# Repartition of the eight PSUM banks in the attention phase: a third buffer for the row-maximum products, one bank for the attention-value accumulators, and a separately scheduled copy-out per head group

A Trainium2 kernel in raw Bass, reviewed for correctness before it was run.

## The reference

~~~python
import numpy as np
import jax
import jax.numpy as jnp
def _softmax(x, axis=-1):
    return jax.nn.softmax(x, axis=axis)
def _gelu(x):
    return jax.nn.gelu(x, approximate=True)
def _silu(x):
    return jax.nn.silu(x)
def _sigmoid(x):
    return jax.nn.sigmoid(x)
def _layernorm(x, axis=-1, eps=1e-05):
    m = jnp.mean(x, axis=axis, keepdims=True)
    v = jnp.var(x, axis=axis, keepdims=True)
    return (x - m) / jnp.sqrt(v + eps)
def _scatter_add(tgt, idx, src, axis=0):
    return tgt.at[idx].add(src)
def _segment_sum(src, seg, n):
    return jax.ops.segment_sum(src, seg, n)
kernel_name = 'mk_flamingo_gated_d1_seqx_r8_948102'
def setup_inputs(seed: int=0):
    np.random.seed(seed)
    _w = jnp.asarray
    def _rec_inputs():
        import jax
        import jax.numpy as jnp
        _rk = jax.random.key(seed)
        x = -0.0002928 + 1 * jax.random.normal(jax.random.fold_in(_rk, 1), (16, 256, 128), jnp.float32)
        _lenS = 256 - jax.random.randint(jax.random.fold_in(_rk, 7), (16,), 0, max(1, 256 // 4) + 1, jnp.int32)
        _lenS2 = 1601 - jax.random.randint(jax.random.fold_in(_rk, 8), (16,), 0, max(1, 1601 // 4) + 1, jnp.int32)
        _ctx_1024P = jax.random.normal(jax.random.fold_in(_rk, 11), (16, 16, 128), jnp.float32)
        _ctx_1024c = jax.random.dirichlet(jax.random.fold_in(_rk, 511), 0.3 * jnp.ones((16,), jnp.float32), (16, 1601))
        _ctx_1024t = jnp.einsum('bsk,bkd->bsd', _ctx_1024c, _ctx_1024P)
        _ctx_1024t = _ctx_1024t * jax.lax.rsqrt(jnp.mean(jnp.square(_ctx_1024t)) + 1e-12) * 0.953939
        ctx_1024 = -1.39393e-06 + 0.999914 * (_ctx_1024t + 0.3 * jax.random.normal(jax.random.fold_in(_rk, 611), (16, 1601, 128), jnp.float32))
        _g = jax.random.normal(jax.random.fold_in(_rk, 9001), (2, 1), jnp.float32)
        _g = jnp.sign(_g) * jnp.maximum(jnp.abs(_g), 1.0) + (_g == 0) * 1.0
        g_xattn = _g[0]
        g_ffn = _g[1]
        return (x, ctx_1024, g_xattn, g_ffn)
    x, ctx_1024, g_xattn, g_ffn = _rec_inputs()
    def _L0_xattn_setup():
        import jax, jax.numpy as jnp
        import numpy as np
        SCALE = 0.125
        key = jax.random.key(seed)
        ks = jax.random.split(key, 7)
        B, N, Dq, Dkv, H = (2, 256, 128, 128, 16)
        Dh = Dq // H
        return {'q': jax.random.normal(ks[0], (B, N, Dq), dtype=jnp.float32), 'k': jax.random.normal(ks[1], (B, N, Dkv), dtype=jnp.float32), 'v': jax.random.normal(ks[2], (B, N, Dkv), dtype=jnp.float32), 'Wq': jax.random.normal(ks[3], (H, Dq, Dh), dtype=jnp.float32) * 0.02, 'Wk': jax.random.normal(ks[4], (H, Dkv, Dh), dtype=jnp.float32) * 0.02, 'Wv': jax.random.normal(ks[5], (H, Dkv, Dh), dtype=jnp.float32) * 0.02, 'Wo': jax.random.normal(ks[6], (Dq, Dq), dtype=jnp.float32) * 0.02}
    _L0_xattn_all = _L0_xattn_setup()
    _L0_xattn_in = {k: v for k, v in _L0_xattn_all.items() if k in ('Wq', 'Wk', 'Wv', 'Wo')}
    del _L0_xattn_all
    def _L0_ffn_setup():
        import jax, jax.numpy as jnp
        import numpy as np
        N_EMBD = 128
        NUM_EXPERTS = 8
        TOP_K = 2
        def new_gelu(x):
            c = jnp.sqrt(2.0 / jnp.pi).astype(x.dtype)
            return 0.5 * x * (1.0 + jnp.tanh(c * (x + 0.044715 * x ** 3)))
        key = jax.random.key(seed)
        ks = jax.random.split(key, 6)
        C, E, H = (N_EMBD, NUM_EXPERTS, 4 * N_EMBD)
        x = jax.random.normal(ks[0], (4, 256, C), dtype=jnp.float32)
        router_w = 0.02 * jax.random.normal(ks[1], (E, C), dtype=jnp.float32)
        w1 = 0.02 * jax.random.normal(ks[2], (E, H, C), dtype=jnp.float32)
        b1 = jnp.zeros((E, H), dtype=jnp.float32)
        w2 = 0.02 * jax.random.normal(ks[3], (E, C, H), dtype=jnp.float32)
        b2 = jnp.zeros((E, C), dtype=jnp.float32)
        return {'x': x, 'router_w': router_w, 'w1': w1, 'b1': b1, 'w2': w2, 'b2': b2}
    _L0_ffn_all = _L0_ffn_setup()
    _L0_ffn_in = {k: v for k, v in _L0_ffn_all.items() if k in ('router_w', 'w1', 'b1', 'w2', 'b2')}
    del _L0_ffn_all
    return {'x': x, 'ctx_1024': ctx_1024, 'g_xattn': g_xattn, 'g_ffn': g_ffn, 'L0_xattn_Wq': _L0_xattn_in['Wq'], 'L0_xattn_Wk': _L0_xattn_in['Wk'], 'L0_xattn_Wv': _L0_xattn_in['Wv'], 'L0_xattn_Wo': _L0_xattn_in['Wo'], 'L0_ffn_router_w': _L0_ffn_in['router_w'], 'L0_ffn_w1': _L0_ffn_in['w1'], 'L0_ffn_b1': _L0_ffn_in['b1'], 'L0_ffn_w2': _L0_ffn_in['w2'], 'L0_ffn_b2': _L0_ffn_in['b2']}
def reference(x, ctx_1024, g_xattn, g_ffn, L0_xattn_Wq, L0_xattn_Wk, L0_xattn_Wv, L0_xattn_Wo, L0_ffn_router_w, L0_ffn_w1, L0_ffn_b1, L0_ffn_w2, L0_ffn_b2):
    import jax
    import jax.numpy as jnp
    def _L0_xattn_ref(q, k, v, Wq, Wk, Wv, Wo):
        import jax, jax.numpy as jnp
        import numpy as np
        SCALE = 0.125
        qh = jnp.einsum('bnd,hde->bhne', q, Wq)
        kh = jnp.einsum('bmd,hde->bhme', k, Wk)
        vh = jnp.einsum('bmd,hde->bhme', v, Wv)
        scores = jnp.einsum('bhne,bhme->bhnm', qh, kh) * SCALE
        att = jax.nn.softmax(scores, axis=-1)
        out_h = jnp.einsum('bhnm,bhme->bhne', att, vh)
        B, H, N, Dh = out_h.shape
        concat = out_h.transpose(0, 2, 1, 3).reshape(B, N, H * Dh)
        return jnp.einsum('bnd,od->bno', concat, Wo)
    def _L0_ffn_ref(x, router_w, w1, b1, w2, b2):
        import jax, jax.numpy as jnp
        import numpy as np
        N_EMBD = 128
        NUM_EXPERTS = 8
        TOP_K = 2
        def new_gelu(x):
            c = jnp.sqrt(2.0 / jnp.pi).astype(x.dtype)
            return 0.5 * x * (1.0 + jnp.tanh(c * (x + 0.044715 * x ** 3)))
        B, T, C = x.shape
        E = router_w.shape[0]
        x_flat = x.reshape(B * T, C)
        router_logits = x_flat @ router_w.T
        router_probs = jax.nn.softmax(router_logits, axis=-1)
        top_k_probs, top_k_idx = jax.lax.top_k(router_probs, TOP_K)
        top_k_probs = top_k_probs / (top_k_probs.sum(axis=-1, keepdims=True) + 1e-08)
        cw = (jax.nn.one_hot(top_k_idx, E, dtype=x.dtype) * top_k_probs[..., None]).sum(axis=1)
        output = jnp.zeros_like(x_flat)
        for e in range(E):
            h = new_gelu(x_flat @ w1[e].T + b1[e])
            out_e = h @ w2[e].T + b2[e]
            output = output + cw[:, e:e + 1] * out_e
        return output.reshape(B, T, C)
    x = x + jnp.tanh(g_xattn[0]) * _L0_xattn_ref(_layernorm(x, axis=-1), ctx_1024, ctx_1024, L0_xattn_Wq, L0_xattn_Wk, L0_xattn_Wv, L0_xattn_Wo)
    x = x + jnp.tanh(g_ffn[0]) * _L0_ffn_ref(_layernorm(x, axis=-1), L0_ffn_router_w, L0_ffn_w1, L0_ffn_b1, L0_ffn_w2, L0_ffn_b2)
    return x
_drawn_inputs = setup_inputs
def setup_inputs(seed=0):
    import zlib
    import numpy as np
    out = dict(_drawn_inputs(seed))
    spreads = {'L0_ffn_b1': (0.0, 0.491), 'L0_ffn_b2': (0.0, 0.1)}
    factors = {'ctx_1024': 2.91, 'L0_xattn_Wq': 8.0, 'L0_xattn_Wk': 8.0}
    for name, (base, spread) in spreads.items():
        noise = np.random.default_rng([zlib.crc32(name.encode()), seed]).standard_normal(out[name].shape)
        drawn = base * np.exp(spread * noise) if base else spread * noise
        out[name] = jnp.asarray(drawn.astype(out[name].dtype))
    for name, factor in factors.items():
        out[name] = (out[name] * factor).astype(out[name].dtype)
    return out
~~~

## The kernel before

This version passed the check below.

Parts that the change does not touch are left out, as marked.

~~~python
import math
from contextlib import ExitStack
import concourse.bass as bass
import numpy as np
from concourse import mybir
F32 = mybir.dt.float32
F32R = mybir.dt.float32r
I32 = mybir.dt.int32
ALU = mybir.AluOpType
ACT = mybir.ActivationFunctionType
AX = mybir.AxisListType
B, N, D = 16, 256, 128
M = 1601
H, DH = 16, 8
NE, HID = 8, 512
P = 128
SCALE = 0.125
LN_EPS = 1e-5
TOPK_EPS = 1e-8
NT = N // P
TILES = B * NT
HG = 4
NG = H // HG
KT = -(-M // P)
UNITS = NG * KT
WIN = 402
WSTART = [0, 400, 800, M - WIN]
NW = len(WSTART)
KCH = [(0, 401), (401, 400), (801, 400), (1201, 400)]
VCH = [(0, 4), (4, 4), (8, 4), (12, 1)]
VC = DH + 1
VW = VC * (H - 1) + 32
PARTS = 3
MAXROW = PARTS * HG * DH
SCORE_ROWS = MAXROW + 2
LAG = 3
AHEAD = KT + 5
ST_BUFS = 3
PT_BUFS = 8
BLK = 512
NBLK = B * N // BLK
BT = BLK // P
HC = HID // P
CHUNKS = NBLK * NE * HC
RING = 4
HLAG = 3
CWB = 3
K_PART, Q_PART = (0, 1, 0), (0, 0, 1)
GUESS = float(0x5F3759DF)
NEWTON = 3
PACK_AT = (15, 23, 28, 36)
def key_rows(kt):
    return min(P, M - kt * P)
def schedule():
    ev = []
    n_max = HG * NT * NW
    def maxima(v, part):
        G, kt = divmod(v, KT)
        if G >= B * NG:
            return
        lo, hi = kt * n_max // KT, (kt + 1) * n_max // KT
        cut = [lo, lo + 1, min(lo + 2, hi), hi]
        ev.extend(("MX", G, m) for m in range(cut[part], cut[part + 1]))
        if kt == KT - 1 and part == 2:
            ev.append(("MF", G))
    ev += [("N", "X", 0)] + [("K", 0, c) for c in range(len(KCH))] + [("X", 0), ("Q", 0)]
    ev += [("PK", 0, 0), ("PK", 0, 1)]
    ev += [("V", 0, c) for c in range(len(VCH))]
    for v in range(AHEAD):
        for part in range(3):
            maxima(v, part)
        if v == KT + 1:
            ev += [("MT", 0), ("PK", 0, 2), ("PK", 0, 3)]
    for u in range(B * UNITS):
        b, r = divmod(u, UNITS)
        g, kt = divmod(r, KT)
        ev.append(("S", u, 0))
        maxima(u + AHEAD, 0)
        ev.append(("S", u, 1))
        maxima(u + AHEAD, 1)
        if u % 2 and u >= LAG:
            ev += [("PV", u - LAG), ("PV", u - LAG + 1)]
        maxima(u + AHEAD, 2)
        if kt == 9 and b * NG + g + 1 < B * NG:
            ev.append(("MT", b * NG + g + 1))
        if b + 1 < B:
            ev += [e for at, e in ((0, ("N", "X", b + 1)), (3, ("X", b + 1)), (6, ("Q", b + 1)), (30, ("V", b + 1, 0)),
                                   (32, ("V", b + 1, 1)), (34, ("V", b + 1, 2)),
                                   (37, ("V", b + 1, 3))) if at == r]
            if 11 <= r < 11 + len(KCH):
                ev.append(("K", b + 1, r - 11))
            if r in PACK_AT:
                ev.append(("PK", b + 1, PACK_AT.index(r)))
        if b > 0:
            ev += [e for at, e in ((4, ("F1", b - 1, 0)), (5, ("F1", b - 1, 1)),
                                   (7, ("F2", b - 1)), (10, ("F3", b - 1)), (14, ("N", "L", b - 1)),
                                   (18, ("L", b - 1)),
                                   (20, ("R", b - 1))) if at == r]
    b = B - 1
    ev += [("PV", B * UNITS - n) for n in range(LAG - 1, 0, -1)]
    ev += [("F1", b, 0), ("F1", b, 1), ("F2", b), ("F3", b), ("N", "L", b), ("L", b), ("R", b)]
    return ev
MISC = ("X", "Q", "K", "V", "MT", "F1", "F2", "F3", "L", "R")
def build(nc, x, ctxT, gates, wq, wk, wv, woT, rwT, w1T, b1T, w2T, b2T, ident, ehots, out):
    events = schedule()
    misc_no = {}
    for e in events:
        if e[0] in MISC:
            misc_no[e] = len(misc_no)
    norms = [e[1:] for e in events if e[0] == "N"]
    norm_no = {e: i for i, e in enumerate(norms)}
    ctx = ExitStack()
    with ctx:
        def sb(name, shape, dt=F32):
            return ctx.enter_context(nc.sbuf_tensor(name, shape, dt))
        def sem(name):
            return ctx.enter_context(nc.semaphore(name))
# ... lines 118 to 124 left out
        xn2T = sb("xn2T", [P, B * N])
        kpack = sb("kpack", [P, 2, NG, M], F32R)
        khl = sb("khl", [P, 2, M], F32R)
        qmask = sb("qmask", [P, 2, NG, HG, N], F32R)
        qhl = sb("qhl", [P, 2, N], F32R)
        arena = sb("arena", [P, 2 * M + 2 * KT * VW + PT_BUFS * BLK])
        ctx_f, vaug_f, pt_f = carve(arena, [2 * M, 2 * KT * VW, PT_BUFS * BLK])
        ctx_sb = ctx_f.rearrange("p (k m) -> p k m", k=2)
        vaug = vaug_f.rearrange("p (k t w) -> p k t w", k=2, t=KT)
        pt = pt_f.rearrange("p (k n) -> p k n", k=PT_BUFS)
        hf, cwb, yt, acc, eq_f, oh_f = carve(
            arena, [RING * BLK, CWB * BLK, 2 * BLK, 2 * BLK, TILES * NE, TILES * NE])
        hf, cwb, yt, acc = (v.rearrange("p (k n) -> p k n", n=BLK) for v in (hf, cwb, yt, acc))
        eq, oh1 = (v.rearrange("p (t e) -> p t e", e=NE) for v in (eq_f, oh_f))
        w1h, w1l, w2h, cwhl_f = carve(kpack[:, :, :, :].rearrange("p a g m -> p (a g m)"),
                                      [NE * HID] * 3 + [TILES * 2 * NE])
        cwhl = cwhl_f.rearrange("p (t s e) -> p t s e", s=2, e=NE)
        w2l, hh, hl = carve(qmask[:, :, :, :, :].rearrange("p a g j n -> p (a g j n)"),
                            [NE * HID, RING * BLK, RING * BLK])
        hh, hl = (v.rearrange("p (k n) -> p k n", n=BLK) for v in (hh, hl))
        xh, xl, cwT = carve(khl[:, :, :].rearrange("p s m -> p (s m)"), [2 * BLK] * 3)
        xh, xl, cwT = (v.rearrange("p (k n) -> p k n", n=BLK) for v in (xh, xl, cwT))
        wq_sb, wk_sb, wv_sb, wo_sb = (sb(n, [P, D]) for n in ("wq_sb", "wk_sb", "wv_sb", "wo_sb"))
        id_sb = sb("id_sb", [P, P])
# ... lines 149 to 155 left out
        xnT = sb("xnT", [P, N])
        pv_sb = sb("pv_sb", [P, 2, BLK])
        conc = sb("conc", [P, NT, NG, HG, DH])
        concT = sb("concT", [P, N])
        rden = sb("rden", [P, NT * H // 2])
        mx = sb("mx", [P, NT * HG, NW])
        nmx = sb("nmx", [P, NT * HG])
        mxhl = sb("mxhl", [P, NT, 2, HG], F32R)
        mxT = sb("mxT", [2 * HG, N], F32R)
        bst = sb("bst", [P, NT, 6])
        stat = sb("stat", [P, NT, 2])
        var = sb("var", [P, NT])
        half = sb("half", [P, NT], I32)
        rstd = sb("rstd", [P, NT])
        tmp = sb("tmp", [P, NT])
        lg = sb("lg", [P, TILES, NE])
        cw = sb("cw", [P, TILES, NE])
        top = sb("top", [P, 4, TILES])
        rank = sb("rank", [P, NE])
        ehot_f = sb("ehot_f", [2 * NE, NE])
        ehot = sb("ehot", [2 * NE, NE, P], F32R)
        bank = [ctx.enter_context(nc.psum_tensor(f"bank{i}", [P, BLK], F32)) for i in range(8)]
        st, mxp, pv, misc = bank[0:3], bank[3:5], bank[5:7], bank[7]
        hp, turn = [st[0], st[1], st[2], mxp[0]], mxp[1]
        yp = pv
        s_w = sem("s_w")
        s_w2 = sem("s_w2")
        s_x0 = sem("s_x0")
        s_x = sem("s_x")
        s_ctx = [sem("s_ctx0"), sem("s_ctx1")]
        s_wraw = [sem("s_wraw0"), sem("s_wraw1")]
        s_fill = sem("s_fill")
        s_init = sem("s_init")
        s_seed = sem("s_seed")
        s_pool = sem("s_pool")
        s_tanh = sem("s_tanh")
        s_xn = sem("s_xn")
        s_misc = sem("s_misc")
        s_xnT = sem("s_xnT")
        s_qhi = sem("s_qhi")
        s_qlo = sem("s_qlo")
        s_khi = sem("s_khi")
        s_klo = sem("s_klo")
        s_qd = [[sem(f"s_qd{i}{g}") for g in range(NG)] for i in range(2)]
        s_kd = [[sem(f"s_kd{i}{g}") for g in range(NG)] for i in range(2)]
        s_v = sem("s_v")
        s_mxp = sem("s_mxp")
        s_red = sem("s_red")
        s_mxhl = sem("s_mxhl")
        s_mxT = sem("s_mxT")
        s_mxd = [sem("s_mxd0"), sem("s_mxd1")]
        s_st = sem("s_st")
        s_exp = sem("s_exp")
        s_pv = sem("s_pv")
        s_pvs = sem("s_pvs")
        s_conc = sem("s_conc")
        s_concT = sem("s_concT")
# ... lines 213 to 230 left out
        s_cbp = sem("s_cbp")
        s_cb = sem("s_cb")
        s_yt = sem("s_yt")
        s_acc = sem("s_acc")
        s_tp = sem("s_tp")
        s_o = sem("s_o")
        s_out = sem("s_out")
        signal = {"X": s_xnT, "Q": s_qlo, "K": s_klo, "V": s_v, "MT": s_mxT, "F1": s_conc,
                  "F2": s_concT, "F3": s_res, "L": s_x2T, "R": s_lgt}
        uses = dict.fromkeys(signal, 0)
        read_out = []
        for e in misc_no:
            uses[e[0]] += 1
            read_out.append((signal[e[0]], uses[e[0]]))
        block = ctx.enter_context(nc.Block())
        def waiter(eng):
# ... lines 247 to 253 left out
        def _(eng):
# ... lines 255 to 270 left out
            for e in events:
                if e[0] == "PK":
# ... lines 273 to 276 left out
                    wait(s_klo, len(KCH) * (b + 1))
                    wait(s_st, 2 * UNITS * (b - 1))
                    for part in range(PARTS):
                        r = part * HG * DH
# ... lines 281 to 288 left out
                elif e[0] == "V" and e[2] == len(VCH) - 1:
# ... lines 290 to 293 left out
                    if b == 0:
                        load_expert(0)
                        load_expert(1)
                elif e[0] == "MT":
                    b, g = divmod(e[1], NG)
                    wait(s_mxT, e[1] + 1)
                    for half_no in range(2):
# ... lines 301 to 316 left out
        def _(eng):
# ... lines 318 to 327 left out
            for e in events:
# ... lines 329 to 338 left out
                if i > 0:
                    wait(s_misc, misc_no[norms[i - 1]] + 1)
                for t in range(NT):
                    eng.tensor_scalar(xn[:, t, :], x_sb[:, b * NT + t, :], stat[:, t, 0:1],
                                      rstd[:, t:t + 1], ALU.subtract, ALU.mult).then_inc(s_xn, 1)
            n = 0
            for i in range(NBLK * NE):
                k, ex = divmod(i, NE)
                wait(s_yt, i + 1)
                if ex > 0:
# ... lines 349 to 353 left out
        def _(eng):
            wait = waiter(eng)
            def misc_bank(e):
                if misc_no[e]:
                    wait(*read_out[misc_no[e] - 1])
            n_mx = 0
            wait(s_w, 16 * N_W)
            for e in events:
                kind = e[0]
                if kind == "S":
                    u, p = e[1:]
                    b, r = divmod(u, UNITS)
                    g, kt = divmod(r, KT)
                    G, c, n = b * NG + g, 2 * u + p, key_rows(kt)
                    wait(s_mxd[G % 2], 32 * (G // 2 + 1))
                    wait(s_exp, c - ST_BUFS + 1)
                    eng.matmul(st[c % ST_BUFS][0:n, :],
                               kpack[0:SCORE_ROWS, b % 2, g, kt * P:kt * P + n],
                               qmask[0:SCORE_ROWS, b % 2, g, 2 * p:2 * p + 2, :],
                               start=True, stop=True).then_inc(s_st, 1)
                elif kind == "MX":
                    G, m = e[1:]
                    b, g = divmod(G, NG)
                    tj, w = divmod(m, NW)
                    t, j = divmod(tj, HG)
                    if m == 0:
                        wait(s_qd[b % 2][g], 16 * PARTS * HG * (b // 2 + 1))
                        wait(s_kd[b % 2][g], 16 * PARTS * (b // 2 + 1))
                    wait(s_red, n_mx - 1)
                    eng.matmul(mxp[n_mx % 2][:, 0:WIN],
                               qmask[0:MAXROW, b % 2, g, j, t * P:(t + 1) * P],
                               kpack[0:MAXROW, b % 2, g, WSTART[w]:WSTART[w] + WIN],
                               start=True, stop=True).then_inc(s_mxp, 1)
                    n_mx += 1
                elif kind == "MT":
                    misc_bank(e)
                    wait(s_mxhl, e[1] + 1)
                    for t in range(NT):
                        ins = eng.transpose(
                            misc[0:2 * HG, t * P:(t + 1) * P],
                            mxhl[:, t, :, :].rearrange("p s j -> p (s j)").bitcast(F32), id_sb[:, :])
                    ins.then_inc(s_misc, 1)
                elif kind == "PV":
                    u = e[1]
                    b, r = divmod(u, UNITS)
                    g, kt = divmod(r, KT)
                    n = key_rows(kt)
                    wait(s_v, len(VCH) * (b + 1))
                    wait(s_pvs, b * (NG // 2) + g // 2 - 1)
                    for j in range(HG):
                        if j % 2 == 0:
                            wait(s_exp, 2 * u + j // 2 + 1)
                        h = g * HG + j
                        ins = eng.matmul(
                            pv[g // 2][32 * j:32 * j + 32, (g % 2) * N:(g % 2 + 1) * N],
                            vaug[0:n, b % 2, kt, VC * h:VC * h + 32],
                            pt[0:n, (2 * u + j // 2) % PT_BUFS, (j % 2) * N:(j % 2 + 1) * N],
                            start=(kt == 0), stop=(kt == KT - 1), tile_position=(0, 32 * j))
                    ins.then_inc(s_pv, 1)
                elif kind in ("X", "L"):
                    misc_bank(e)
                    wait(s_xn, NT * (norm_no[e] + 1))
                    for t in range(NT):
                        ins = eng.transpose(misc[:, t * P:(t + 1) * P], xn[:, t, :], id_sb[:, :])
                    ins.then_inc(s_misc, 1)
                elif kind == "Q":
                    misc_bank(e)
                    wait(s_xnT, e[1] + 1)
                    eng.matmul(misc[:, 0:N], wq_sb[:, :], xnT[:, :],
                               start=True, stop=True).then_inc(s_misc, 1)
                elif kind == "K":
                    b, c = e[1:]
                    k0, kn = KCH[c]
                    misc_bank(e)
                    wait(s_ctx[b % 2], 16 * (b // 2 + 1))
                    eng.matmul(misc[:, 0:kn], wk_sb[:, :], ctx_sb[:, b % 2, k0:k0 + kn],
                               start=True, stop=True).then_inc(s_misc, 1)
                elif kind == "V":
                    b, c = e[1:]
                    misc_bank(e)
                    t0, tn = VCH[c]
                    for i in range(tn):
                        n = key_rows(t0 + i)
                        ins = eng.matmul(misc[0:n, i * D:(i + 1) * D],
                                         ctx_sb[:, b % 2, (t0 + i) * P:(t0 + i) * P + n],
                                         wv_sb[:, :], start=True, stop=True)
                    ins.then_inc(s_misc, 1)
                elif kind == "F1":
                    b, i = e[1:]
                    misc_bank(e)
                    wait(s_pvs, 2 * b + i + 1)
                    for q in range(2 * NT):
                        at = q % NT * 2 + q // NT
                        ins = eng.transpose(misc[:, at * P:(at + 1) * P],
                                            pv_sb[:, i, q * P:(q + 1) * P], id_sb[:, :])
                    ins.then_inc(s_misc, 1)
                elif kind == "F2":
                    misc_bank(e)
                    wait(s_conc, 2 * (e[1] + 1))
                    for t in range(NT):
                        ins = eng.transpose(misc[:, t * P:(t + 1) * P],
                                            conc[:, t, :, :, :].rearrange("p g j e -> p (g j e)"),
                                            id_sb[:, :])
                    ins.then_inc(s_misc, 1)
                elif kind == "R":
                    b = e[1]
                    misc_bank(e)
                    wait(s_x2T, b + 1)
                    for t in range(NT):
                        i = b * NT + t
                        ins = eng.matmul(misc[:, t * NE:(t + 1) * NE], xn2T[:, i * P:(i + 1) * P],
                                         rw_sb[:, :], start=True, stop=True)
                    ins.then_inc(s_misc, 1)
                elif kind == "F3":
                    misc_bank(e)
                    wait(s_concT, e[1] + 1)
                    wait(s_w2, 16 * N_W2)
                    for t in range(NT):
                        ins = eng.matmul(misc[:, t * P:(t + 1) * P], concT[:, t * P:(t + 1) * P],
                                         wo_sb[:, :], start=True, stop=True)
                    ins.then_inc(s_misc, 1)
            wait(s_exp, 2 * B * UNITS)
            wait(s_red, n_mx)
            def weight_rows(k):
                wait(s_cw, 1)
                wait(s_o, k - 1)
                wait(s_cwT, k)
                for t in range(BT):
                    ins = eng.transpose(
                        turn[0:2 * NE, t * P:(t + 1) * P],
                        cwhl[:, k * BT + t, :, :].rearrange("p s e -> p (s e)").bitcast(F32),
                        id_sb[:, :])
                ins.then_inc(s_cwp, 1)
            def spread_weights(i):
                k, ex = divmod(i, NE)
                wait(s_cwT, k + 1)
                wait(s_cb, i)
                if i == 0:
                    wait(*read_out[-1])
                eng.matmul(misc[:, :], ehot[:, ex, :], cwT[0:2 * NE, k % 2, :],
                           start=True, stop=True).then_inc(s_cbp, 1)
            def turn_back(k):
                wait(s_acc, (NE - 1) * (k + 1))
                wait(s_cwT, min(k + 2, NBLK))
                for t in range(BT):
                    ins = eng.transpose(turn[:, t * P:(t + 1) * P],
                                        acc[:, k % 2, t * P:(t + 1) * P], id_sb[:, :])
                ins.then_inc(s_tp, 1)
            for q in range(CHUNKS + HLAG + 2 * HC):
                i, c = divmod(q, HC)
                if q < CHUNKS:
                    k, ex = divmod(i, NE)
                    w = slice((ex * HC + c) * P, (ex * HC + c + 1) * P)
                    if k == 0 and c == 0:
                        wait(s_wh, ex + 1)
                        wait(s_wl, ex + 1)
                    wait(s_xh, k + 1)
                    wait(s_xl, k + 1)
                    wait(s_hg, q - RING + 1)
                    pairs = ((w1h, xh), (w1h, xl), (w1l, xh))
                    for n, (lhs, rhs) in enumerate(pairs):
                        ins = eng.matmul(hp[q % RING][:, :], lhs[:, w], rhs[:, k % 2, :],
                                         start=(n == 0), stop=(n == 2))
                    ins.then_inc(s_hp, 1)
                f = q - HLAG
                if 0 <= f < CHUNKS:
                    i2, c2 = divmod(f, HC)
                    w = slice(((i2 % NE) * HC + c2) * P, ((i2 % NE) * HC + c2 + 1) * P)
                    wait(s_hl, f + 1)
                    if c2 == 0:
                        wait(s_yt, i2 - 1)
                    for n, (lhs, rhs) in enumerate(((w2h, hh), (w2h, hl), (w2l, hh))):
                        ins = eng.matmul(yp[i2 % 2][:, :], lhs[:, w], rhs[:, f % RING, :],
                                         start=(c2 == 0 and n == 0),
                                         stop=(c2 == HC - 1 and n == 2))
                    ins.then_inc(s_f2, 1)
                i3, c3 = divmod(q - 2 * HC + 1, HC)
                if c3 == 0 and 0 <= i3 < NBLK * NE:
                    if i3 == 0:
                        weight_rows(0)
                    spread_weights(i3)
                if c3 == 2 and i3 >= 0:
                    k3, e3 = divmod(i3, NE)
                    if e3 == 5 and k3 + 1 < NBLK:
                        weight_rows(k3 + 1)
                    if e3 == 1 and k3 > 0:
                        turn_back(k3 - 1)
            turn_back(NBLK - 1)
        @block.scalar
        def _(eng):
            wait = waiter(eng)
            for e in events:
                kind = e[0]
                if kind == "S":
                    u, p = e[1:]
                    c, n = 2 * u + p, key_rows(u % KT)
                    wait(s_st, c + 1)
                    wait(s_pv, (c - PT_BUFS) // 2 + 1)
                    eng.activation(pt[0:n, c % PT_BUFS, :], st[c % ST_BUFS][0:n, :], ACT.Exp,
                                   scale=SCALE).then_inc(s_exp, 1)
                elif kind == "PV":
                    b, r = divmod(e[1], UNITS)
                    if r % (2 * KT) == 2 * KT - 1:
                        wait(s_pv, e[1] + 1)
                        if b > 0:
                            wait(s_misc, misc_no["F1", b - 1, 1] + 1)
                        i = r // (2 * KT)
                        eng.activation(pv_sb[:, i, :], pv[i][:, :], ACT.Copy).then_inc(s_pvs, 1)
                elif kind == "X":
                    wait(s_misc, misc_no[e] + 1)
                    eng.activation(xnT[:, :], misc[:, 0:N], ACT.Copy).then_inc(s_xnT, 1)
                elif kind == "L":
                    wait(s_misc, misc_no[e] + 1)
                    eng.activation(xn2T[:, e[1] * N:(e[1] + 1) * N], misc[:, 0:N],
                                   ACT.Copy).then_inc(s_x2T, 1)
                elif kind == "Q":
                    b = e[1]
                    wait(s_misc, misc_no[e] + 1)
                    if b > 0:
                        for g in range(NG):
                            wait(s_qd[(b - 1) % 2][g], 16 * PARTS * HG * ((b - 1) // 2 + 1))
                    eng.activation(qhl[:, 0, :], misc[:, 0:N], ACT.Copy).then_inc(s_qhi, 1)
                elif kind == "K":
                    b, c = e[1:]
                    k0, kn = KCH[c]
                    wait(s_misc, misc_no[e] + 1)
                    if b > 0 and c == 0:
                        for g in range(NG):
                            wait(s_kd[(b - 1) % 2][g], 16 * PARTS * ((b - 1) // 2 + 1))
                    eng.activation(khl[:, 0, k0:k0 + kn], misc[:, 0:kn], ACT.Copy).then_inc(s_khi, 1)
                elif kind == "V":
                    b, c = e[1:]
                    t0, tn = VCH[c]
                    n = key_rows(t0 + tn - 1)
                    wait(s_misc, misc_no[e] + 1)
                    wait(s_pv, UNITS * (b - 1))
                    if b == 0:
                        wait(s_init, N_INIT)
                    eng.activation(
                        vaug[0:n, b % 2, t0:t0 + tn, 0:VC * H]
                        .rearrange("p t (h c) -> p t h c", c=VC)[:, :, :, 0:DH],
                        misc[0:n, 0:tn * D].rearrange("p (t h e) -> p t h e", t=tn, e=DH),
                        ACT.Copy).then_inc(s_v, 1)
                elif kind == "MT":
                    G = e[1]
                    wait(s_misc, misc_no[e] + 1)
                    if G > 0:
                        wait(s_mxd[(G - 1) % 2], 32 * ((G - 1) // 2 + 1))
                    eng.activation(mxT[:, :], misc[0:2 * HG, 0:N], ACT.Copy).then_inc(s_mxT, 1)
                elif kind == "F2":
                    wait(s_misc, misc_no[e] + 1)
                    eng.activation(concT[:, :], misc[:, 0:N], ACT.Copy).then_inc(s_concT, 1)
                elif kind == "N" and e[1:] == ("X", 1):
                    wait(s_w2, 16 * N_W2)
                    eng.activation(tgate[:, :], gate[:, :], ACT.Tanh).then_inc(s_tanh, 1)
            def split_block(k):
                wait(s_hp, HC * NE * (k - 1))
                eng.activation(xh[:, k % 2, :], xn2T[:, k * BLK:(k + 1) * BLK],
                               ACT.Copy).then_inc(s_xh, 1)
            def split_weights(ex):
                w = slice(ex * HID, (ex + 1) * HID)
                wait(s_wraw[ex % 2], 32 * (ex // 2 + 1))
                eng.activation(w1h[:, w], wraw[:, ex % 2, 0, :], ACT.Copy)
                eng.activation(w2h[:, w], wraw[:, ex % 2, 1, :], ACT.Copy).then_inc(s_wh, 1)
            wait(s_pv, B * UNITS)
            split_weights(0)
            split_block(0)
            wait(s_lg, 1)
            eng.activation(lg[:, :, :], lg[:, :, :], ACT.Exp).then_inc(s_pe, 1)
            for q in range(CHUNKS + 2 * HC):
                i, c = divmod(q, HC)
                k, ex = divmod(i, NE)
                if q < CHUNKS:
                    wait(s_hp, q + 1)
                    wait(s_hl, q - RING + 1)
                    eng.activation(hf[:, q % RING, :], hp[q % RING][:, :], ACT.Gelu_apprx_tanh,
                                   bias=b1_sb[:, ex * HC + c:ex * HC + c + 1]).then_inc(s_hg, 1)
                    if q % 2 == 0:
                        wait(s_hg, q + 1)
                        wait(s_f2, q - RING + 1)
                        eng.activation(hh[:, q % RING, :], hf[:, q % RING, :],
                                       ACT.Copy).then_inc(s_hh, 1)
                    if c == 0 and k == 0 and ex + 1 < NE:
                        split_weights(ex + 1)
                    if c == 1 and ex == NE - 1 and k + 1 < NBLK:
                        split_block(k + 1)
                i3, c3 = divmod(q - 2 * HC + 1, HC)
                if c3 == 0 and 0 <= i3 < NBLK * NE:
                    if i3 == 0:
                        wait(s_cwp, 1)
                        eng.activation(cwT[0:2 * NE, 0, :], turn[0:2 * NE, :],
                                       ACT.Copy).then_inc(s_cwT, 1)
                    wait(s_cbp, i3 + 1)
                    wait(s_yt, i3 - CWB + 1)
                    eng.activation(cwb[:, i3 % CWB, :], misc[:, :], ACT.Copy).then_inc(s_cb, 1)
                if c3 == 2 and i3 >= 0:
                    k3, e3 = divmod(i3, NE)
                    if e3 == 5 and k3 + 1 < NBLK:
                        wait(s_cwp, k3 + 2)
                        wait(s_cbp, NE * k3)
                        eng.activation(cwT[0:2 * NE, (k3 + 1) % 2, :], turn[0:2 * NE, :],
                                       ACT.Copy).then_inc(s_cwT, 1)
        @block.vector
        def _(eng):
            wait = waiter(eng)
            own = [0]
            def done(ins):
                ins.then_inc(s_dve, 1)
                own[0] += 1
                eng.wait_ge(s_dve, own[0])
            def added(i):
                return 0 if i < 0 else (i // NE) * (NE - 1) + i % NE
            def add_to_x(eng, wait, k):
                wait(s_tp, k + 1)
                xb = x_sb[:, k * BT:(k + 1) * BT, :].rearrange("p t d -> p (t d)")
                eng.scalar_tensor_tensor(xb, turn[:, :], tgate[:, 1:2], xb,
                                         ALU.mult, ALU.add).then_inc(s_o, 1)
            eng.memset(vaug, 1.0).then_inc(s_init, 1)
            for e in range(NE):
                eng.memset(rank[:, e:e + 1], float(NE - e)).then_inc(s_init, 1)
            n_mx = 0
            for e in events:
                kind = e[0]
                if kind == "MX":
                    G, m = e[1:]
                    tj, w = divmod(m, NW)
                    wait(s_mxp, n_mx + 1)
                    eng.tensor_reduce(mx[:, tj, w:w + 1], mxp[n_mx % 2][:, 0:WIN],
                                      AX.X, ALU.max).then_inc(s_red, 1)
                    n_mx += 1
                elif kind == "MF":
                    G = e[1]
                    wait(s_red, n_mx)
                    if G > 0:
                        wait(s_misc, misc_no[("MT", G - 1)] + 1)
                    done(eng.tensor_reduce(nmx[:, :], mx[:, :, :], AX.X, ALU.max,
                                           negate=True))
                    neg = nmx[:, :].rearrange("p (t j) -> p t j", t=NT)
                    done(eng.tensor_copy(mxhl[:, :, 0, :], neg))
                    eng.tensor_tensor(mxhl[:, :, 1, :], neg, mxhl[:, :, 0, :].bitcast(F32),
                                      ALU.subtract).then_inc(s_mxhl, 1)
                elif kind == "Q":
                    wait(s_qhi, e[1] + 1)
                    eng.tensor_tensor(qhl[:, 1, :], misc[:, 0:N], qhl[:, 0, :].bitcast(F32),
                                      ALU.subtract).then_inc(s_qlo, 1)
                elif kind == "K":
                    b, c = e[1:]
                    k0, kn = KCH[c]
                    wait(s_khi, len(KCH) * b + c + 1)
                    eng.tensor_tensor(khl[:, 1, k0:k0 + kn], misc[:, 0:kn],
                                      khl[:, 0, k0:k0 + kn].bitcast(F32),
                                      ALU.subtract).then_inc(s_klo, 1)
                elif kind == "F1":
                    i = e[2]
                    wait(s_misc, misc_no[e] + 1)
                    fin = misc[:, :].rearrange("p (q c) -> p q c", c=32)
                    done(eng.reciprocal(rden[:, :], fin[:, :, DH]))
                    if i == 0 and e[1] > 0:
                        wait(s_misc, misc_no["F2", e[1] - 1] + 1)
                    eng.tensor_tensor(
                        conc[:, :, 2 * i:2 * i + 2, :, :].rearrange("p t g j e -> p t (g j) e"),
# ... lines 715 to 717 left out
                        ALU.mult).then_inc(s_conc, 1)
                elif kind == "F3":
                    b = e[1]
                    wait(s_misc, misc_no[e] + 1)
                    wait(s_tanh, 1)
                    xb = x_sb[:, b * NT:(b + 1) * NT, :].rearrange("p t d -> p (t d)")
                    eng.scalar_tensor_tensor(xb, misc[:, 0:N], tgate[:, 0:1], xb,
                                             ALU.mult, ALU.add).then_inc(s_res, 1)
                elif kind == "R":
                    b = e[1]
                    wait(s_misc, misc_no[e] + 1)
                    eng.tensor_copy(
                        lg[:, b * NT:(b + 1) * NT, :].rearrange("p t e -> p (t e)"),
                        misc[:, 0:NT * NE]).then_inc(s_lgt, 1)
                elif kind == "N":
                    _, which, b = e
                    if which == "X":
# ... lines 735 to 750 left out
            def split_weights(ex):
                w = slice(ex * HID, (ex + 1) * HID)
                wait(s_wh, ex + 1)
                eng.tensor_tensor(w1l[:, w], wraw[:, ex % 2, 0, :], w1h[:, w].bitcast(F32),
# ... lines 755 to 768 left out
            wait(s_w2, 16 * N_W2)
            eng.tensor_copy(ehot[:, :, :], ehot_f[:, :].unsqueeze(2).to_broadcast([2 * NE, NE, P]))
            wait(s_pe, 1)
            done(eng.tensor_reduce(den, lg[:, :, :], AX.X, ALU.add))
# ... lines 773 to 795 left out
            for q in range(CHUNKS + 3 * HC):
                i, c = divmod(q, HC)
                k, ex = divmod(i, NE)
                if q < CHUNKS:
                    wait(s_hg, q + 1)
                    wait(s_f2, q - RING + 1)
                    if q % 2 == 0:
                        wait(s_hh, q // 2 + 1)
# ... lines 804 to 813 left out
                if c3 == 0 and 0 <= i3 < NBLK * NE:
                    k3, e3 = divmod(i3, NE)
                    wait(s_f2, HC * (i3 + 1))
                    wait(s_cb, i3 + 1)
                    if e3 == 0:
                        wait(s_tp, k3 - 1)
                        dst = acc[:, k3 % 2, :]
                    else:
                        wait(s_acc, added(i3 - 2))
                        dst = yt[:, i3 % 2, :]
                    eng.scalar_tensor_tensor(dst, yp[i3 % 2][:, :], b2_sb[:, e3:e3 + 1],
                                             cwb[:, i3 % CWB, :], ALU.add, ALU.mult)\
                       .then_inc(s_yt, 1)
                if c3 == 3 and i3 >= 0 and i3 % NE == 1 and 0 < i3 // NE:
                    add_to_x(eng, wait, i3 // NE - 1)
            add_to_x(eng, wait, NBLK - 1)
N_W, N_W2 = 4, 6
N_INIT = 1 + NE
_INS = ["x", "ctxT", "gates", "wq", "wk", "wv", "woT", "rwT", "w1T", "b1T", "w2T", "b2T", "ident",
        "ehots"]
def _lay_out(i):
    a = {k: np.asarray(v) for k, v in i.items()}
    heads = lambda w: w.transpose(1, 0, 2).reshape(D, D)
    return {
# ... lines 838 to 851 left out
        "ehots": np.tile(np.eye(NE, dtype=np.float32), (2, 1)),
    }
def kernel(**inputs):
# ... lines 855 to 859 left out
    for name in _INS:
        a = np.ascontiguousarray(laid[name])
        arrays[f"in_{name}"] = a
        args.append(nc.dram_tensor(f"in_{name}", a.shape, mybir.dt.from_np(a.dtype),
                                   kind="ExternalInput").ap())
    out = nc.dram_tensor("out_x", (B * N, D), F32, kind="ExternalOutput").ap()
# ... lines 866 to 869 left out
~~~

## The change

The row-maximum matmuls get a third PSUM bank, so the PE can run further ahead of the Vector engine's `tensor_reduce`. The bank comes from the attention-value accumulators, which now alternate between the two 256-column halves of bank 6. A new event `PC` makes the Scalar engine copy each finished head group out of its half shortly after its last product, so that the half is free two groups later. The expert phase keeps its banks 0–3, 4, 5–6 and 7, with waits moved ahead of it to cover the new owners.

~~~diff
--- before.py
+++ after.py
@@ -35,8 +35,9 @@
 SCORE_ROWS = MAXROW + 2
 LAG = 3
 AHEAD = KT + 5
 ST_BUFS = 3
+MX_BUFS = 3
 PT_BUFS = 8
 BLK = 512
 NBLK = B * N // BLK
 BT = BLK // P
@@ -74,8 +75,10 @@
     for u in range(B * UNITS):
         b, r = divmod(u, UNITS)
         g, kt = divmod(r, KT)
         ev.append(("S", u, 0))
+        done = [v for v in (u - 1 - LAG, u - LAG) if u % 2 == 0 and v >= 0 and v % KT == KT - 1]
+        ev.extend(("PC", v // KT) for v in done)
         maxima(u + AHEAD, 0)
         ev.append(("S", u, 1))
         maxima(u + AHEAD, 1)
         if u % 2 and u >= LAG:
@@ -97,9 +100,9 @@
                                    (18, ("L", b - 1)),
                                    (20, ("R", b - 1))) if at == r]
     b = B - 1
     ev += [("PV", B * UNITS - n) for n in range(LAG - 1, 0, -1)]
-    ev += [("F1", b, 0), ("F1", b, 1), ("F2", b), ("F3", b), ("N", "L", b), ("L", b), ("R", b)]
+    ev += [("PC", B * NG - 1), ("F1", b, 0), ("F1", b, 1), ("F2", b), ("F3", b), ("N", "L", b), ("L", b), ("R", b)]
     return ev
 MISC = ("X", "Q", "K", "V", "MT", "F1", "F2", "F3", "L", "R")
 def build(nc, x, ctxT, gates, wq, wk, wv, woT, rwT, w1T, b1T, w2T, b2T, ident, ehots, out):
     events = schedule()
@@ -174,11 +177,10 @@
         rank = sb("rank", [P, NE])
         ehot_f = sb("ehot_f", [2 * NE, NE])
         ehot = sb("ehot", [2 * NE, NE, P], F32R)
         bank = [ctx.enter_context(nc.psum_tensor(f"bank{i}", [P, BLK], F32)) for i in range(8)]
-        st, mxp, pv, misc = bank[0:3], bank[3:5], bank[5:7], bank[7]
-        hp, turn = [st[0], st[1], st[2], mxp[0]], mxp[1]
-        yp = pv
+        st, mxp, pv, misc = bank[0:ST_BUFS], bank[3:3 + MX_BUFS], bank[6], bank[7]
+        hp, turn, yp, spread = bank[0:RING], bank[4], bank[5:7], misc
         s_w = sem("s_w")
         s_w2 = sem("s_w2")
         s_x0 = sem("s_x0")
         s_x = sem("s_x")
@@ -378,10 +380,10 @@
                     t, j = divmod(tj, HG)
                     if m == 0:
                         wait(s_qd[b % 2][g], 16 * PARTS * HG * (b // 2 + 1))
                         wait(s_kd[b % 2][g], 16 * PARTS * (b // 2 + 1))
-                    wait(s_red, n_mx - 1)
-                    eng.matmul(mxp[n_mx % 2][:, 0:WIN],
+                    wait(s_red, n_mx - MX_BUFS + 1)
+                    eng.matmul(mxp[n_mx % MX_BUFS][:, 0:WIN],
                                qmask[0:MAXROW, b % 2, g, j, t * P:(t + 1) * P],
                                kpack[0:MAXROW, b % 2, g, WSTART[w]:WSTART[w] + WIN],
                                start=True, stop=True).then_inc(s_mxp, 1)
                     n_mx += 1
@@ -398,15 +400,15 @@
                     b, r = divmod(u, UNITS)
                     g, kt = divmod(r, KT)
                     n = key_rows(kt)
                     wait(s_v, len(VCH) * (b + 1))
-                    wait(s_pvs, b * (NG // 2) + g // 2 - 1)
+                    wait(s_pvs, b * NG + g - 1)
                     for j in range(HG):
                         if j % 2 == 0:
                             wait(s_exp, 2 * u + j // 2 + 1)
                         h = g * HG + j
                         ins = eng.matmul(
-                            pv[g // 2][32 * j:32 * j + 32, (g % 2) * N:(g % 2 + 1) * N],
+                            pv[32 * j:32 * j + 32, (g % 2) * N:(g % 2 + 1) * N],
                             vaug[0:n, b % 2, kt, VC * h:VC * h + 32],
                             pt[0:n, (2 * u + j // 2) % PT_BUFS, (j % 2) * N:(j % 2 + 1) * N],
                             start=(kt == 0), stop=(kt == KT - 1), tile_position=(0, 32 * j))
                     ins.then_inc(s_pv, 1)
@@ -440,9 +442,9 @@
                     ins.then_inc(s_misc, 1)
                 elif kind == "F1":
                     b, i = e[1:]
                     misc_bank(e)
-                    wait(s_pvs, 2 * b + i + 1)
+                    wait(s_pvs, b * NG + 2 * i + 2)
                     for q in range(2 * NT):
                         at = q % NT * 2 + q // NT
                         ins = eng.transpose(misc[:, at * P:(at + 1) * P],
                                             pv_sb[:, i, q * P:(q + 1) * P], id_sb[:, :])
@@ -473,8 +475,10 @@
                                          wo_sb[:, :], start=True, stop=True)
                     ins.then_inc(s_misc, 1)
             wait(s_exp, 2 * B * UNITS)
             wait(s_red, n_mx)
+            wait(s_pvs, B * NG)
+            wait(*read_out[-1])
             def weight_rows(k):
                 wait(s_cw, 1)
                 wait(s_o, k - 1)
                 wait(s_cwT, k)
@@ -487,11 +491,9 @@
             def spread_weights(i):
                 k, ex = divmod(i, NE)
                 wait(s_cwT, k + 1)
                 wait(s_cb, i)
-                if i == 0:
-                    wait(*read_out[-1])
-                eng.matmul(misc[:, :], ehot[:, ex, :], cwT[0:2 * NE, k % 2, :],
+                eng.matmul(spread[:, :], ehot[:, ex, :], cwT[0:2 * NE, k % 2, :],
                            start=True, stop=True).then_inc(s_cbp, 1)
             def turn_back(k):
                 wait(s_acc, (NE - 1) * (k + 1))
                 wait(s_cwT, min(k + 2, NBLK))
@@ -550,16 +552,15 @@
                     wait(s_st, c + 1)
                     wait(s_pv, (c - PT_BUFS) // 2 + 1)
                     eng.activation(pt[0:n, c % PT_BUFS, :], st[c % ST_BUFS][0:n, :], ACT.Exp,
                                    scale=SCALE).then_inc(s_exp, 1)
-                elif kind == "PV":
-                    b, r = divmod(e[1], UNITS)
-                    if r % (2 * KT) == 2 * KT - 1:
-                        wait(s_pv, e[1] + 1)
-                        if b > 0:
-                            wait(s_misc, misc_no["F1", b - 1, 1] + 1)
-                        i = r // (2 * KT)
-                        eng.activation(pv_sb[:, i, :], pv[i][:, :], ACT.Copy).then_inc(s_pvs, 1)
+                elif kind == "PC":
+                    b, g = divmod(e[1], NG)
+                    wait(s_pv, KT * (e[1] + 1))
+                    if b > 0:
+                        wait(s_misc, misc_no["F1", b - 1, g // 2] + 1)
+                    cols = slice(g % 2 * N, (g % 2 + 1) * N)
+                    eng.activation(pv_sb[:, g // 2, cols], pv[:, cols], ACT.Copy).then_inc(s_pvs, 1)
                 elif kind == "X":
                     wait(s_misc, misc_no[e] + 1)
                     eng.activation(xnT[:, :], misc[:, 0:N], ACT.Copy).then_inc(s_xnT, 1)
                 elif kind == "L":
@@ -644,9 +645,9 @@
                         eng.activation(cwT[0:2 * NE, 0, :], turn[0:2 * NE, :],
                                        ACT.Copy).then_inc(s_cwT, 1)
                     wait(s_cbp, i3 + 1)
                     wait(s_yt, i3 - CWB + 1)
-                    eng.activation(cwb[:, i3 % CWB, :], misc[:, :], ACT.Copy).then_inc(s_cb, 1)
+                    eng.activation(cwb[:, i3 % CWB, :], spread[:, :], ACT.Copy).then_inc(s_cb, 1)
                 if c3 == 2 and i3 >= 0:
                     k3, e3 = divmod(i3, NE)
                     if e3 == 5 and k3 + 1 < NBLK:
                         wait(s_cwp, k3 + 2)
@@ -677,9 +678,9 @@
                 if kind == "MX":
                     G, m = e[1:]
                     tj, w = divmod(m, NW)
                     wait(s_mxp, n_mx + 1)
-                    eng.tensor_reduce(mx[:, tj, w:w + 1], mxp[n_mx % 2][:, 0:WIN],
+                    eng.tensor_reduce(mx[:, tj, w:w + 1], mxp[n_mx % MX_BUFS][:, 0:WIN],
                                       AX.X, ALU.max).then_inc(s_red, 1)
                     n_mx += 1
                 elif kind == "MF":
                     G = e[1]
~~~

## The check

The check is the build for the chip, then a run in the instruction-level simulator with its race detector on. The run must end, and the outputs must be finite and agree with the reference within bounds. The ways it can end:

A. it passes
B. a data race: two accesses to the same memory (SBUF, PSUM or DRAM) that nothing orders, a PSUM bank conflict among them
C. a semaphore race: a wait that different increments can meet, or an increment or clear that is not ordered with a wait and can change what the wait sees
D. deadlock or hang: instructions wait on each other for ever, whether the build finds the cycle, the simulator stops, or the run times out
E. NaN or inf turns up in an output or on the way
F. wrong values: finite, but they differ from the reference by more than the check allows
G. a read of memory that was never written or still holds another tile's data, or an access out of bounds
H. the build refuses the kernel: no space, an operand or instruction that the hardware rules do not allow, or a check of the builder such as low-precision accumulation
I. the chip stops the program with an error

## The review, before the run

**Bank 6 (`pv`), the riskiest place.**
- PE writes half `g % 2` in `PV`, and ScalarE reads that half in `PC`.
- Reuse of the same half: group G waits `wait(s_pvs, b * NG + g - 1)`, so the copy of G-2 is done. Correct.
- The copy waits `wait(s_pv, KT * (e[1] + 1))`, so every product of its own group has landed. Correct byte by byte.
- The other half is in the same 2 KiB bank and on the same four quadrants. The Trainium skill's PSUM page says that two engines in one bank and quadrant collide even at disjoint columns. So PC(G) must also be ordered against the PVs of group G+1.

Against earlier PVs:
- PVs go in pairs at odd u, and PC stands after `("S", u, 0)` at the next even u.
- ScalarE's exp of that S waits `wait(s_st, c + 1)`, and PE issued the S after the pair. PC therefore follows PV 13 as well as PV 12. Safe.

Against later PVs, take G = 0:
- PC 0 is at u = 16. ScalarE's order is exp chunk 32, PC 0, exp chunk 33.
- PE's next PVs are 14 and 15, at u = 17 after S(17,1). They belong to group 1, the other half of bank 6.
- S(17,1) is chunk 35, and `wait(s_exp, c - ST_BUFS + 1)` asks for 33. That is chunk 32 finished, the instruction just before PC 0. One more count would have covered the copy.
- PV 14 waits `s_exp` 29 and 30, and `s_pvs` 0. None covers PC 0.
- The MX between them waits only on `s_red`, from VectorE.
- No misc event falls in this stretch. PC is at r = 16, 28, 42 and 2; X at r = 3 comes after the PVs.

For odd G = 1, PC 1 is at u = 28 and PV 26 at u = 29. PV 26 needs `s_pvs >= 1`, which is PC 0, and S(29,1) needs `s_exp >= 57`, the exp just before PC 1. Unordered again.

So a ScalarE read and PE writes in bank 6 have no semaphore between them. For most groups an S and an MX matmul give some slack in time. From u = 814 there is no MX left, so at PC 62 (u = 822) only one S matmul separates them. The old layout copied one bank while PE accumulated in another.

**Accumulation bits.** `start=(kt == 0)` clears bits over the whole bank, but the other half's group has already finished on PE. Data is kept, and the old code also read a half after such a clear. Safe.

**`mxp`, three banks.** Slot `n_mx % MX_BUFS` waits `s_red >= n_mx - 2`, so the reduce of n_mx-3 is done. Both sides use modulus 3. Safe.

**PC counts.** Each v appears once: v = u-4 if even, u-3 if odd. The last loop PC is G = 62 at u = 822; G = 63 is appended. There are 64 increments, matching `wait(s_pvs, B * NG)`.

**`pv_sb`.** F1 waits `b * NG + 2 * i + 2`, so both halves are present. PC waits for F1 of the previous batch before overwriting. PC of g = 3 is at r = 2, ahead of F1 at r = 4 and 5. Safe.

**Deadlock.** PC needs PVs that PE issues before S(u,0), and those need older exps. PV's `s_pvs` wait is for a copy far earlier in ScalarE's order. No cycle.

**Expert phase.** Banks 0–2 are covered by the `s_exp` wait, 3–5 by `s_red`, 6 by `s_pvs`, and 7 by `wait(*read_out[-1])`. The last signal is R's `s_lgt`, which depends on nothing later on PE. Safe.

**Shapes and numerics.** The column slices are 256 wide on both sides, and the arithmetic is unchanged.

The least trusted place is the PC copy beside the next PV pair in bank 6. The remaining doubt is whether the detector judges PSUM by bank or only by bytes.

A 0.29, B 0.61, C 0.02, D 0.02, E 0.01, F 0.02, G 0.01, H 0.01, I 0.01.

Forecast: B.

## The result

The version failed with a data race.

~~~text
PsumBankConflict: PSUM bank conflict (core 0): PE WRITE(bank6) and the earlier Activation READ(bank6) both use PSUM bank 6, partitions 0-31, and nothing orders them: the earlier instruction is Activation instruction #53 and engine PE is only synchronized with Activation instructions through #52. Two engines may not access one 2048-byte PSUM bank within the same 32-partition quadrant at the same time, reads included and whether or not their bytes overlap (here partitions 0-127 on Activation and 0-31 on PE): the bank is one single-ported RAM per partition and the hardware does not arbitrate. On trn2 the NEFF runs to completion and NRT reports TRAINIUM_NC_ERROR_TYPE_PSUM_COLLISION (NRT_EXEC_COMPLETED_WITH_ERR, code 1004), a colliding read can return corrupted data and a colliding Activation or DVE write is mostly dropped; measured for every pairing of a PE write, an Activation read or write and a DVE read or write in one block, clean across quadrants and across banks. Order the two with a semaphore wait, or put them on different banks. (neuron-cc's scheduler fences such pairs, in a pass concourse does not run; Tile serializes the accesses to each PSUM bank.)
Prior Instruction I-17040 : ACT Activation out=[dt.float32@pv_sb_set:[[1024, 128], [1, 256]]] in=[dt.float32@bank6_set:[[512, 128], [1, 256]], 0, 1, 0] func=ActivationFunctionType.Copy  update:S[s_pvs]++1
Current Instruction I-2777 :  PE Matmult out=[dt.float32@bank6_set+256:[[512, 32], [1, 256]]] in=[dt.float32@arena_set+9592:[[11640, 128], [1, 256]], dt.float32@arena_set+3405:[[11640, 128], [1, 32]]] start_tensor_calc=False stop_tensor_calc=False tile_size=(128, 32) tile_position=(0, 0) 
~~~

## The repair

A later version passed the same check. Against the failing version:

~~~diff
--- before.py
+++ after.py
@@ -58,37 +58,41 @@
     def maxima(v, part):
         G, kt = divmod(v, KT)
         if G >= B * NG:
             return
         lo, hi = kt * n_max // KT, (kt + 1) * n_max // KT
         cut = [lo, lo + 1, min(lo + 2, hi), hi]
         ev.extend(("MX", G, m) for m in range(cut[part], cut[part + 1]))
         if kt == KT - 1 and part == 2:
             ev.append(("MF", G))
+    def last(v):
+        return v % KT == KT - 1
     ev += [("N", "X", 0)] + [("K", 0, c) for c in range(len(KCH))] + [("X", 0), ("Q", 0)]
     ev += [("PK", 0, 0), ("PK", 0, 1)]
     ev += [("V", 0, c) for c in range(len(VCH))]
     for v in range(AHEAD):
         for part in range(3):
             maxima(v, part)
         if v == KT + 1:
             ev += [("MT", 0), ("PK", 0, 2), ("PK", 0, 3)]
     for u in range(B * UNITS):
         b, r = divmod(u, UNITS)
         g, kt = divmod(r, KT)
         ev.append(("S", u, 0))
-        done = [v for v in (u - 1 - LAG, u - LAG) if u % 2 == 0 and v >= 0 and v % KT == KT - 1]
-        ev.extend(("PC", v // KT) for v in done)
+        if u >= LAG and last(u - LAG):
+            ev.append(("PC", (u - LAG) // KT))
         maxima(u + AHEAD, 0)
         ev.append(("S", u, 1))
         maxima(u + AHEAD, 1)
         if u % 2 and u >= LAG:
-            ev += [("PV", u - LAG), ("PV", u - LAG + 1)]
+            ev += [("PV", v) for v in (u - LAG, u - LAG + 1) if v % 2 or not last(v)]
+        elif u % 2 == 0 and u >= LAG and last(u - LAG + 1):
+            ev.append(("PV", u - LAG + 1))
         maxima(u + AHEAD, 2)
         if kt == 9 and b * NG + g + 1 < B * NG:
             ev.append(("MT", b * NG + g + 1))
         if b + 1 < B:
             ev += [e for at, e in ((0, ("N", "X", b + 1)), (3, ("X", b + 1)), (6, ("Q", b + 1)), (30, ("V", b + 1, 0)),
                                    (32, ("V", b + 1, 1)), (34, ("V", b + 1, 2)),
                                    (37, ("V", b + 1, 3))) if at == r]
             if 11 <= r < 11 + len(KCH):
                 ev.append(("K", b + 1, r - 11))
@@ -395,19 +399,19 @@
                             misc[0:2 * HG, t * P:(t + 1) * P],
                             mxhl[:, t, :, :].rearrange("p s j -> p (s j)").bitcast(F32), id_sb[:, :])
                     ins.then_inc(s_misc, 1)
                 elif kind == "PV":
                     u = e[1]
                     b, r = divmod(u, UNITS)
                     g, kt = divmod(r, KT)
                     n = key_rows(kt)
                     wait(s_v, len(VCH) * (b + 1))
-                    wait(s_pvs, b * NG + g - 1)
+                    wait(s_pvs, b * NG + g)
                     for j in range(HG):
                         if j % 2 == 0:
                             wait(s_exp, 2 * u + j // 2 + 1)
                         h = g * HG + j
                         ins = eng.matmul(
                             pv[32 * j:32 * j + 32, (g % 2) * N:(g % 2 + 1) * N],
                             vaug[0:n, b % 2, kt, VC * h:VC * h + 32],
                             pt[0:n, (2 * u + j // 2) % PT_BUFS, (j % 2) * N:(j % 2 + 1) * N],
                             start=(kt == 0), stop=(kt == KT - 1), tile_position=(0, 32 * j))
~~~

## Which parts matter

Each of these was run through the same check:

- only the part of the repair at lines 67 to 67 (from `ev += [("N", "X", 0)] + [("K", 0, c) for c in range(len(KCH))] + [("X"`) of the failing version: failed with a data race, as before
- only the part of the repair at lines 404 to 404 (from `wait(s_pvs, b * NG + g - 1)`) of the failing version: deadlocked ("DeadlockException: Deadlock detected! / simulate(): machine quiescent with 66 timeline(s) still parked — deadlock: /   core 0 I-1400: parked on SemWait { wait: SyncWait { sync_type: semaphore, id: 110, ant_name: Some("s_seed"), wait_mode: sem_ge_imm, wait_value: Some(3), wait_reg: None }, receive_overhead_ns: 35 }")
- the repair without its part at lines 79 to 80 (from `done = [v for v in (u - 1 - LAG, u - LAG) if u % 2 == 0 and v >= 0 and`) of the failing version: deadlocked ("DeadlockException: Deadlock detected! / simulate(): machine quiescent with 66 timeline(s) still parked — deadlock: /   core 0 I-1400: parked on SemWait { wait: SyncWait { sync_type: semaphore, id: 110, ant_name: Some("s_seed"), wait_mode: sem_ge_imm, wait_value: Some(3), wait_reg: None }, receive_overhead_ns: 35 }")
- the repair without its part at lines 85 to 85 (from `ev += [("PV", u - LAG), ("PV", u - LAG + 1)]`) of the failing version: passed the check
- the repair without its part at lines 404 to 404 (from `wait(s_pvs, b * NG + g - 1)`) of the failing version: failed with a data race ("PsumBankConflict: PSUM bank conflict (core 0): Activation READ(bank6) and the earlier PE WRITE(bank6) both use PSUM bank 6, partitions 0-31, and nothing orders them: the earlier instruction is PE instruction #199 and engine Activation is only synchronized with PE instructions through #195. Two engines may not access one 2048-byte PSUM bank within the same 32-partition quadrant at the same time, reads included and whether or not their bytes overlap (here partitions 0-31 on PE and 0-127 on Activation): the bank is one single-ported RAM per partition and th")

## Why

The fault is that the copy-out of one half of bank 6 and the products of the next head group have no order between them. The old line `wait(s_pvs, b * NG + g - 1)` makes group G wait only for the copies through G-2, which protects the bytes of its own half. `pv` is now the single bank 6, so copy G-1, still reading the other half, shares a bank and all four quadrants with those products.

The message can be counted out.

- **The PE write.** Its arena offset 9592 is 2048 past the start of `pt` (7544), which is slot 4. Offset 3405 is 203 past the start of `vaug` (3202): key tile 1, head 4. Together they give the first matmul of PV 14, in group 1.
- **The Activation read.** Activation has run 11 instructions up to `("MT", 0)`, one tanh, 33 exps (chunks 0 to 32), X, Q, four K and one MT, which makes 52. PC 0 is #53.
- **The missing edge.** PV 14 is issued at u = 17, after S(17,1). That S is chunk 35, and `wait(s_exp, c - ST_BUFS + 1)` asks for 33, so chunk 32 is finished. That is Activation #52. The first matmul of PV 14 itself needs only `s_v` 4, `s_exp` 29 and `s_pvs` 0.

The cure needs two parts of the repair together.

- **Line 404** becomes `wait(s_pvs, b * NG + g)`: every product of group G waits for copy G-1. Without this part, the rest still failed, at PV 13. There PE #195 is S(15,0), which Activation knows through exp chunk 30. After it come MX, S(15,1) and MX, and #199 is the first matmul of PV 13.
- **Lines 79 to 80** move the copy of even groups from u = v+4 to u = v+3, where v is the group's last unit. For odd groups both versions give v+3.

Line 404 alone deadlocked. In PE's order PV 13 (u = 15) stands before S(16,0). In ScalarE's order the exp of S(16,0), chunk 32, stands before PC 0. PV 13 waits for PC 0, PC 0 stands behind that exp, and the exp waits for the score matmul behind PV 13. The repair without lines 79 to 80 has the same cycle. The printed `s_seed` wait is only one of 66 parked timelines. It does not name the cycle, and the code that uses `s_seed` is left out above.

With both parts, PC 0 stands after exp chunk 30 and waits for `s_pv` 13, which is PV 12. PV 13 then waits for PC 0. The bank is ordered in both directions by semaphores, so this cures the conflict and does not merely hide it. The price is that PE can no longer accumulate one half while ScalarE copies the other.

Line 85, which issues an even last product one unit earlier, is not needed: the repair without it passed. It lets PE do score work between the last product of an even group and the first of the next, but its effect on time was not run. Line 67 only defines the helper `last`.

Not settled: the runs shown name conflicts only around PC 0. The later groups follow from the same lines by reading.

## On a chip

Yes, it can do harm: the Trainium skill's PSUM page reports that a ScalarE read and a PE write in one bank and quadrant at the same time, even at disjoint columns, raise `PSUM_COLLISION` (status 1004) and can corrupt the read. The tool message says the same. Whether the copy and PV 14 would really coincide in time on a chip was not run.

## The review in hindsight

The review was right, at the exact pair the tool named. The deciding step was to judge bank 6 by bank rather than by byte ("PC(G) must also be ordered against the PVs of group G+1"). It then counted the one indirect edge: S(17,1) is chunk 35 and asks for `s_exp` 33, "the instruction just before PC 0". That is the tool's #52 against #53.

Its one open doubt, whether the detector goes by bank or by bytes, is answered by the message: "whether or not their bytes overlap". The 0.29 left on a pass rested largely on that doubt.

Its claims for G = 1 and PC 62 follow from the same arithmetic, but the run stopped at the first conflict and does not show them. No real flaw appears in the steps.

## What to carry to other kernels

When two buffers are merged into halves of one PSUM bank, recheck every pair of engines by bank and quadrant. A wait that frees the same half does not by itself order a copy of the other half. Count what an indirect semaphore really covers: here it stopped one instruction short of the copy. Before raising a wait on a copy, place the copy in its engine's order, because a copy that stands behind work the waiter must still issue turns the race into a deadlock.
